# A change to a kernel

A Trainium2 kernel in raw Bass. Each change is traced through the code before it is run; then its result is given, and at the end why.

## The inputs

The reference program's inputs, by name, type and shape:

~~~text
L0_attn_x: float32 [4, 512, 128]
L0_attn_W_in: float32 [128, 128]
L0_attn_b_in: float32 [128]
L0_attn_log_A: float32 [128]
L0_attn_B_vec: float32 [128]
L0_attn_C: float32 [128, 128]
L0_attn_D: float32 [128]
L0_ffn_w_gate: float32 [352, 128]
L0_ffn_w_up: float32 [352, 128]
L0_ffn_w_down: float32 [128, 352]
L1_attn_Wq: float32 [128, 1024]
L1_attn_Wk: float32 [128, 1024]
L1_attn_Wv: float32 [128, 1024]
L1_attn_pre_proj: float32 [16, 16]
L1_attn_post_proj: float32 [16, 16]
L1_attn_mem_k: float32 [16, 16, 64]
L1_attn_mem_v: float32 [16, 16, 64]
L1_attn_Wo: float32 [1024, 128]
L1_attn_bo: float32 [128]
L1_ffn_w12: float32 [8, 256, 128]
L1_ffn_w3: float32 [8, 128, 128]
L1_ffn_shared_w1: float32 [512, 128]
L1_ffn_shared_w2: float32 [512, 128]
L1_ffn_shared_w3: float32 [128, 512]
L1_ffn_router_w: float32 [8, 128]
L1_ffn_expert_bias: float32 [8]
~~~

## The kernel

This version passes the check below. Parts that the changes do not touch are left out, as marked.

~~~python
import concourse.bass as bass
from concourse import mybir
from contextlib import ExitStack
F32 = mybir.dt.float32
I32 = mybir.dt.int32
BF16 = mybir.dt.bfloat16
ALU = mybir.AluOpType
ACT = mybir.ActivationFunctionType
AX = mybir.AxisListType
P = 128
B, T, D = 4, 512, 128
TT = T // P
FI, QB = 352, 16
FCH = [(0, 128), (128, 128), (256, 96)]
H, DH, MEM, TOPK = 16, 64, 16, 64
C = H * DH // P
HD = D + MEM
PART = P // H
PAIRS = P // PART * HD
NE, RH, SH = 8, 128, 4
UNITS = NE + SH
W = MEM + T
NT = [MEM + P * (t + 1) for t in range(TT)]
OFF = [sum(NT[:t]) for t in range(TT)]
STOT = sum(NT)
HEADS = B * H
TURNS = [(t, jt) for jt in range(TT) for t in range(jt, TT)]
DOWN = 2.0 ** -64
HIDDEN = -2.0 ** -4
LOW = -3e38
REST = 0x7FFFFFFF
TWO = 0x40000000
LEAST = 2.0 ** -126
WIN = 8
AIM = TOPK - 0.5
GAIN = 0.7
BELOW = -16.0
SAMPLE = (48, 128)
EPS = 1e-5
def mix_jobs():
    for i in range(2):
        for lo in range(0, PAIRS, 512):
            yield i, lo, min(PAIRS, lo + 512)
    yield 2, 0, 2 * D
def first_on_vector(g):
    return 2 + g % 2
ORDER = [(b, u) for pair in ((0, 1), (2, 3)) for us in (range(SH), range(SH, UNITS)) for b in pair for u in us]
def unit(i):
    return ORDER[i]
def last_unit(b):
    return ORDER.index((b, UNITS - 1))
def mixed_layers_kernel(nc, xT, W_in, b_in, log_A, B_vec, Cm, Dv, w_gate, w_up, w_down, WqT, WkT, WvT,
                        pre, post, memkT, memvT, Wo, bo, w12T, w3T, s1T, s2T, s3T, rwT, ebias, steer, outT):
    ctx = ExitStack()
    with ctx:
        def sb(name, shape, dt=F32):
            return ctx.enter_context(nc.sbuf_tensor(name, shape, dt))
        def pb(name, cols):
            return ctx.enter_context(nc.psum_tensor(name, [P, cols], F32))
        names = {}
        def sem(name):
            if name not in names:
                names[name] = ctx.enter_context(nc.semaphore(name))
            return names[name]
# ... lines 65 to 69 left out
        earlier = sb("earlier", [P, NE, NE])
# ... lines 71 to 91 left out
        AT, G = per_head[0][:, :, 0:D], per_head[0][:, :, D:HD]
        Bw, UmT = per_head[1][:, :, 0:D], per_head[1][:, :, D:HD]
        um_turned = sb("um_turned", [P, H, MEM])
        heads_store = [nc.dram_tensor(f"heads_store{i}", [P, H * HD], F32, kind="Internal").ap() for i in range(2)]
        mixed_store = [nc.dram_tensor(f"mixed_store{i}", [P, PAIRS], F32, kind="Internal").ap() for i in range(2)]
# ... lines 97 to 108 left out
        rstd = sb("rstd", [P, B * TT])
        hsilu = sb("hsilu", [P, 2, FI])
        qmax = sb("qmax", [P, TT * FI // QB])
        qrec = sb("qrec", [P, TT * FI // QB])
        turned = sb("turned", [P, 7, T])
        hqT = turned[:, 0:6, :].rearrange("p (a k) n -> p a k n", a=2)
        diag = turned[:, 0:B, :]
        diag3 = [turned[:, i, :] for i in (6, 0, 1, 2)]
        Y = [sb(f"Y{i}", [P, W]) for i in range(2)]
        U_st = [turned[:, 3 + i, :].rearrange("p (t d) -> p t d", t=TT) for i in range(2)]
        PT = turned[:, 0:3, :].rearrange("p i n -> p (i n)")[:, 0:P * len(TURNS)]
        mem_w = sb("mem_w", [P, TT, H, MEM])
        memT = turned[:, 5:7, :]
        Sx = [sb(f"Sx{i}", [P, TT, W]) for i in range(2)]
        Ex = [sb(f"Ex{i}", [P, TT, W]) for i in range(2)]
        h_tok = [x[:, :, :].rearrange("p t n -> p (t n)")[:, 0:TT * FI].rearrange("p (t f) -> p t f", t=TT) for x in Sx + Ex]
        work = sb("work", [P, TT, W])
        qe = work[:, :, :].rearrange("p t n -> p (t n)")[:, 0:TT * FI]
        mixed_flat = mixed[:, :]
        def tiles_of(flat):
            return [flat[:, OFF[t]:OFF[t] + NT[t]] for t in range(TT)]
        y = [tiles_of(mixed_flat[:, STOT * i:STOT * i + STOT]) for i in range(2)]
        near = tiles_of(mixed_flat[:, 2 * STOT:3 * STOT])
        steer_s = sb("steer_s", [P, 12, TT])
        size = [sb(f"size{i}", [P, TT]) for i in range(2)]
        cf = [sb(f"cf{i}", [P, 5, TT]) for i in range(2)]
        moved = sb("moved", [P, TT])
        nthr = [[sb(f"nthr{i}_{k}", [P, TT]) for k in range(2)] for i in range(2)]
        spread = sb("spread", [P, TT, P])
        above = sb("above", [P, TT])
        signs = sb("signs", [P, TT])
        least = sb("least", [P, 1])
        over = [sb(f"over{i}", [P, TT]) for i in range(2)]
        unread = [sb(f"unread{i}", [P, STOT], BF16) for i in range(3)]
        away = sb("away", [P, TT])
        away2 = sb("away2", [P, TT])
        flips = sb("flips", [P, TT], I32)
        odd2 = sb("odd2", [P, 2 * WIN])
        top = sb("top", [P, TT, WIN])
        further = sb("further", [P, TT, WIN])
        pick = sb("pick", [P, TT, 2 * WIN])
        vk_far = sb("vk_far", [P, TT])
        picked_top = sb("picked_top", [P, TT, WIN])
        vk = sb("vk", [P, TT])
        yk = sb("yk", [P, TT])
        hits = sb("hits", [1, 2 + TT], I32)
        top_all = sb("top_all", [P, 8])
        rmax = [sb(f"rmax{i}", [P, TT]) for i in range(2)]
        nmax = [sb(f"nmax{i}", [P, TT]) for i in range(2)]
        rsum = sb("rsum", [P, TT])
        rinv = [sb(f"rinv{i}", [P, TT]) for i in range(2)]
        RT = B * TT
        score = sb("score", [P, RT, NE])
        sbias = sb("sbias", [P, RT, NE])
        cmpg = Sx[0][:, :, :].rearrange("p t n -> p (t n)")[:, 0:TT * NE * NE].rearrange("p (t a c) -> p t a c", t=TT, a=NE)
        cmpe = Sx[1][:, :, :].rearrange("p t n -> p (t n)")[:, 0:TT * NE * NE].rearrange("p (t a c) -> p t a c", t=TT, a=NE)
        diag4 = [x[:, :, :].rearrange("p t n -> p (t n)")[:, TT * NE * NE + k * T:TT * NE * NE + k * T + T] for x in Sx for k in range(2)]
        rank = sb("rank", [P, TT, NE])
        gate = sb("gate", [P, TT, NE])
        gates = sb("gates", [P, RT, 3 * NE], BF16)
        gT = [x[0:3 * NE, 0:T] for x in unread]
        mo_s = Ex[0][:, 0:2, 0:T]
        mo_h = Ex[1][:, 0:2, 0:T]
        bA = pb("bA", 512)
        bBC = pb("bBC", 1024)
        bE = pb("bE", 512)
        bFGI = pb("bFGI", 1536)
        bF, bG, bI = (bFGI[:, 512 * i:512 * i + 512] for i in range(3))
        bH = pb("bH", 512)
        quad = [bA[:, :], bBC[:, 0:512], bBC[:, 512:1024], bI]
        scores_in = [bA[:, 0:NT[0]], bA[:, OFF[1]:OFF[1] + NT[1]], bBC[:, 0:NT[2]], bBC[:, 512 - MEM:1024]]
        hits_in = bA[0:1, 512 - 2 * TT * WIN:512].rearrange("p (t k) -> p t k", t=TT)
        ln4_bank = [bBC[:, 0:512], bBC[:, 512:1024], bA[:, :], bF]
        half_bank = [(bBC[:, 0:512], bI), (bA[:, :], bBC[:, 512:1024])]
        ln3_bank = [bH[:, :], bF, bG, bI]
        octo = quad + [bE[:, :], bF, bG, bH[:, :]]
        block = ctx.enter_context(nc.Block())
        mm = nc.tensor.matmul
        loads = {
            "w_small": [(win_s[:, :], W_in), (c_s[:, :], Cm), (vecs[:, 0:1], b_in), (vecs[:, 1:2], log_A),
                        (vecs[:, 2:3], B_vec), (vecs[:, 3:4], Dv), (vecs[:, 4:5], bo), (steer_s[:, :, :], steer)],
            "w_fp4": [(wg_raw[:, i, 0:2, :], w[0:256, :].rearrange("(c p) d -> p c d", p=P))
                      for i, w in enumerate((w_gate, w_up))]
                     + [(wg_raw[0:96, i, 2, :], w[256:352, :]) for i, w in enumerate((w_gate, w_up))]
                     + [(wd_raw[:, :], w_down)],
            "w_qk": [(wq_s[:, :, :], WqT), (wk_s[:, :, :], WkT), (mk_s[:, :, :], memkT)],
            "w_vo": [(wv_s[:, :, :], WvT), (wo_s[:, :, :], Wo), (mv_s[:, :, :], memvT)],
            "w_mix": [(spread_heads[i][H * k:H * k + H, H * k:H * k + H], w) for i, w in enumerate((pre, post)) for k in range(PART)],
            "w_moe": [(w12_s[:, :, :], w12T), (w3_s[:, :, :], w3T), (s1_s[:, :], s1T), (s2_s[:, :], s2T),
                      (s3_s[:, :, :], s3T), (rw_s[:, :], rwT), (eb_s[:, :], ebias.broadcast_to((P, NE)))],
        }
        LOADED = {k: 16 * len(v) for k, v in loads.items()}
        @block.sync
        def _(sp):
            for b in range(B):
                sp.dma_start(xr[:, b, :], xT[b, :, :]).then_inc(sem(f"x_loaded{b}"), 16)
            for key in ("w_small", "w_qk", "w_fp4", "w_vo", "w_mix"):
                if key == "w_mix":
                    sp.wait_ge(sem("heads_zeroed"), 1)
                for dst, src in loads[key]:
                    sp.dma_start(dst, src).then_inc(sem(key), 16)
            for i in range(2):
                sp.wait_ge(sem("heads_copied"), 6 * i + 6)
                sp.dma_start(heads_store[i], per_head[i][:, :, :].rearrange("p h n -> p (h n)")).then_inc(sem(f"heads_stored{i}"), 16)
            for i in range(2):
                sp.wait_ge(sem(f"heads_stored{i}"), 16)
                for k in range(PART):
                    rows = slice(H * k, H * k + H)
                    sp.dma_start(turned_heads[i][rows, :].rearrange("p (s n) -> p s n", n=HD),
                                 heads_store[i][rows, :].rearrange("s (h n) -> h s n", n=HD)).then_inc(sem(f"heads_turned{i}"), 16)
            for dst, src in loads["w_moe"]:
                sp.dma_start(dst, src).then_inc(sem("w_moe"), 16)
            for i in range(2):
                sp.wait_ge(sem("mix_copied"), 5 * i + 5)
                sp.dma_start(mixed_store[i], turned_heads[i]).then_inc(sem(f"mix_stored{i}"), 16)
                sp.wait_ge(sem(f"mix_stored{i}"), 16)
# ... lines 225 to 232 left out
        def _(pe):
# ... lines 234 to 266 left out
            def means(q, sequences):
                for b in sequences:
                    if q == 0:
                        pe.wait_ge(sem(f"x_loaded{b}"), 16)
                    else:
                        pe.wait_ge(sem("res_ready"), b + 1)
                    mm(quad[b], mean_w[:, :], xr[:, b, :], start=True, stop=True).then_inc(sem("ln_mean"), 1)
            def deviations(q):
                for b in range(B):
                    pe.wait_ge(sem("ln_sq"), B * q + b + 1)
                    for t in range(TT):
                        last = mm(quad[b][:, t:t + 1], sq[:, b, t * P:t * P + P], mean_w[:, 0:1], start=True, stop=True)
                    last.then_inc(sem("ln_var"), 1)
                for b in range(B):
                    pe.wait_ge(sem("ln_diag"), B * q + b + 1)
                    mm(quad[b], ones_w[:, :], diag[:, b, :], start=True, stop=True).then_inc(sem("ln_wide"), 1)
# ... lines 283 to 314 left out
            def gate_up(b, tiles):
                pe.wait_ge(sem("xqT_copied"), b + 1)
                for t in tiles:
                    i = TT * b + t
                    if i >= 2:
                        pe.wait_ge(sem("h_tok_done"), i - 1)
                    mm(quad[i % 2][:, 0:FI], sq[:, b, t * P:t * P + P], guT[:, 0, :], start=True, stop=True)
                    mm(quad[2 + i % 2][:, 0:FI], sq[:, b, t * P:t * P + P], guT[:, 1, :], start=True, stop=True).then_inc(sem("gu_done"), 1)
# ... lines 323 to 334 left out
            def mean3(b):
                pe.wait_ge(sem("res_ready"), B + b + 1)
                mm(ln3_bank[b], mean_w[:, :], xr[:, b, :], start=True, stop=True).then_inc(sem("ln_mean"), 1)
            def var3(b):
                pe.wait_ge(sem("ln_sq"), 2 * B + b + 1)
                for t in range(TT):
                    last = mm(ln3_bank[b][:, t:t + 1], sq[:, b, t * P:t * P + P], mean_w[:, 0:1], start=True, stop=True)
                last.then_inc(sem("ln_var"), 1)
            def wide3(b):
                pe.wait_ge(sem("ln_diag"), 2 * B + b + 1)
                mm(ln3_bank[b], ones_w[:, :], diag3[b], start=True, stop=True).then_inc(sem("ln_wide"), 1)
# ... lines 346 to 358 left out
            def keys(g):
                b, h = divmod(g, H)
                if g >= 4:
                    pe.wait_ge(sem("u_copied"), g - 3)
                elif g:
                    pe.wait_ge(sem("y_copied"), g)
                mm(bE[:, :], AT[:, h, :], xn[:, b, :], start=True, stop=True).then_inc(sem("y_done"), 1)
            def projected(g):
                b, h = divmod(g, H)
                pe.wait_ge(sem("y_copied"), min(g + 4, HEADS))
                for jt in range(TT):
                    done = mm(bE[:, jt * P:jt * P + P], xn[:, b, jt * P:jt * P + P], Bw[:, h, :], start=True, stop=True)
                done.then_inc(sem("projected"), 1)
            def scores(g):
                b, h = divmod(g, H)
                k = Y[g % 2]
                pe.wait_ge(sem("g_staged"), g + 1)
                pe.wait_ge(sem("y_copied"), g + 1)
                if g:
                    pe.wait_ge(sem("fetched"), TT * (g - 1) + 2)
                for t in range(TT):
                    x_t = xn[:, b, t * P:t * P + P]
                    if t == 2 and g:
                        pe.wait_ge(sem("fetched"), TT * g)
                    if t < 3:
                        last = mm(scores_in[t], x_t, k[:, 0:NT[t]], start=True, stop=True)
                    else:
                        mm(scores_in[3][:, 0:MEM], x_t, k[:, 0:MEM], start=True, stop=True).then_inc(sem("s_done"), 1)
                        last = mm(scores_in[3][:, MEM:W], x_t, k[:, MEM:W], start=True, stop=True)
                    if t in (1, 3):
                        last.then_inc(sem("s_done"), 1)
            def turn_weights(g):
                pe.wait_ge(sem("spread_ready"), g + 1)
                for k, (t, jt) in enumerate(TURNS):
                    a = MEM + jt * P
                    last = mm(bFGI[:, k * P:k * P + P], Ex[g % 2][:, t, a:a + P], spread[:, t, :], start=True, stop=True)
                last.then_inc(sem("turned_all"), 1)
            def values(g):
                b, h = divmod(g, H)
                u = U_st[g % 2]
                pe.wait_ge(sem("u_copied"), g + 1)
# ... lines 400 to 408 left out
            def found(g):
                pe.wait_ge(sem("pick_ready"), g + 1)
                mm(hits_in, ones_w[:, 0:1], pick[:, :, :], start=True, stop=True).then_inc(sem("hits_ready"), 1)
            def turn_memory(b):
                pe.wait_ge(sem("mem_ready"), H * (b + 1))
                pe.wait_ge(sem("pt_copied"), H * (b + 1))
                for i in range(2):
                    for t in range(TT):
                        last = nc.tensor.transpose(bFGI[:, i * T + t * P:i * T + t * P + P], mem_w[:, t, 8 * i:8 * i + 8, :], ident[:, :])
                last.then_inc(sem("memT_done"), 1)
            def memory_values(b):
                pe.wait_ge(sem("memT_copied"), b + 1)
                for i in range(2):
                    last = mm(bH[:, :], Um[:, i, :], memT[:, i, :], start=False, stop=i == 1)
                last.then_inc(sem("att_done"), 1)
# ... lines 424 to 452 left out
            def mean4(b):
                pe.wait_ge(sem("sum_taken"), b + 1)
                mm(ln4_bank[b], mean_w[:, :], xr[:, b, :], start=True, stop=True).then_inc(sem("ln_mean"), 1)
            def var4(b):
                pe.wait_ge(sem("ln_sq"), 3 * B + b + 1)
                for t in range(TT):
                    last = mm(ln4_bank[b][:, t:t + 1], sq[:, b, t * P:t * P + P], mean_w[:, 0:1], start=True, stop=True)
                last.then_inc(sem("ln_var"), 1)
            def wide4(b):
                pe.wait_ge(sem("ln_diag"), 3 * B + b + 1)
                mm(ln4_bank[b], ones_w[:, :], diag4[b], start=True, stop=True).then_inc(sem("ln_wide"), 1)
            def route(b):
                pe.wait_ge(sem("ln_out"), 3 * B + b + 1)
                for t in range(TT):
                    last = mm(bE[:, (TT * b + t) * NE:(TT * b + t + 1) * NE], xn[:, b, t * P:t * P + P], rw_s[:, :], start=True, stop=True)
                last.then_inc(sem("route_done"), 1)
            def turn_gates(b):
                pe.wait_ge(sem("gates_ready"), b + 1)
                if b % 2:
                    pe.wait_ge(sem("gT_copied"), b)
                for t in range(TT):
                    last = mm(octo[4][0:3 * NE, t * P:t * P + P], gates[:, TT * b + t, :], ident_h[:, :], start=True, stop=True)
                last.then_inc(sem("gT_done"), 1)
            def up(i):
                b, u = unit(i)
                pe.wait_ge(sem("ln_out"), 3 * B + max(b + 1, min(2 * i + 1, 3)))
                if i >= 2:
                    pe.wait_ge(sem("mo_ready"), i - 1)
                if u >= SH:
                    e = u - SH
                    if e == 0:
                        pe.wait_ge(sem("gT_copied"), 2 * (b // 2) + 2)
                    w1, w2 = w12_s[:, e, 0:RH], w12_s[:, e, RH:2 * RH]
                    mm(octo[4 + i % 2], onehot[:, e, :], gT[b % 2][:, :], start=True, stop=True)
                else:
                    w1, w2 = s1_s[:, u * P:u * P + P], s2_s[:, u * P:u * P + P]
                mm(half_bank[i % 2][0], w1, xn[:, b, :], start=True, stop=True)
                mm(half_bank[i % 2][1], w2, xn[:, b, :], start=True, stop=True).then_inc(sem("mo_up"), 1)
            def down4(i):
                b, u = unit(i)
                if u == 0 and b >= 2:
                    pe.wait_ge(sem("out_ready"), b - 1)
                pe.wait_ge(sem("mo_ready"), i + 1)
                w = s3_s[:, u, :] if u < SH else w3_s[:, u - SH, :]
                last = mm(octo[6 + b % 2], w, mo_h[:, i % 2, :], start=u == 0, stop=u == UNITS - 1)
                last.then_inc(sem("mo_down"), 1)
            for g in range(-2, HEADS + 1):
                if g == 1:
                    pe.wait_ge(sem("ln_out"), 3 * B)
                if 0 <= g - 1:
                    turn_weights(g - 1)
                if g == HEADS:
                    wide4(0)
                    wide4(1)
                    pe.wait_ge(sem("hits_read"), HEADS)
                    mean4(2)
                if 0 <= g < HEADS:
                    found(g)
                    projected(g)
                if 0 <= g - 1:
                    values(g - 1)
                if g and g % H == 0:
                    turn_memory(g // H - 1)
                if 0 <= g + 3 < HEADS:
                    scores(g + 3)
                if g + 4 < HEADS:
                    keys(g + 4)
                if g == -2:
                    mean3(3)
                if g == -1:
                    for b in range(1, B):
                        var3(b)
                    for b in range(1, B):
                        wide3(b)
                if g == HEADS:
                    var4(2)
                    up(0)
                if g and g % H == 0:
                    memory_values(g // H - 1)
                if g == HEADS - 2:
                    pe.wait_ge(sem("fetched"), TT * HEADS)
                    mean4(0)
                    mean4(1)
                if g == HEADS - 1:
                    var4(0)
                    var4(1)
            wide4(2)
            mean4(3)
            for i in range(B * UNITS):
                b, u = unit(i)
                if b % 2 and u == SH - 1:
                    turn_gates(b)
                if i + 1 < B * UNITS:
                    up(i + 1)
                if b % 2 and u == SH - 2:
                    turn_gates(b - 1)
                down4(i)
                if i == 0:
# ... lines 551 to 558 left out
        def _(act):
            cp = ACT.Copy
            jobs = enumerate(mix_jobs())
            def head_copies(i):
                for k in range(2):
                    for half in range(2):
                        act.wait_ge(sem(f"heads_done{half}"), 3 * i + k + 1)
                        nc.scalar.activation(per_head[i][:, 8 * k + half:8 * k + 8:2, 0:D], octo[4 + 2 * half + k].rearrange("p (h d) -> p h d", h=4), cp).then_inc(sem("heads_copied"), 1)
                for half in range(2):
                    act.wait_ge(sem(f"heads_done{half}"), 3 * i + 3)
                    nc.scalar.activation(per_head[i][:, half:H:2, D:HD], octo[4 + 2 * half][:, 0:C * MEM].rearrange("p (h m) -> p h m", h=C), cp).then_inc(sem("heads_copied"), 1)
# ... lines 570 to 580 left out
            def squares(q, sequences):
                for b in sequences:
                    act.wait_ge(sem("ln_xc"), B * q + b + 1)
                    nc.scalar.activation(sq[:, b, :], xc[:, b, :], ACT.Square).then_inc(sem("ln_sq"), 1)
# ... lines 585 to 616 left out
            def silus(b, tiles):
                for i in (TT * b + t for t in tiles):
                    act.wait_ge(sem("gu_done"), i + 1)
                    nc.scalar.activation(hsilu[:, i % 2, :], quad[i % 2][:, 0:FI], ACT.Silu).then_inc(sem("hsilu_ready"), 1)
# ... lines 621 to 627 left out
            def hidden_copies(b):
                banks = (bE, bF, bG) if b < B - 1 else (bF, bG, bI)
                for k, (o, n) in enumerate(FCH):
                    act.wait_ge(sem("hqT_done"), 3 * b + k + 1)
                    nc.scalar.activation(hqT[0:n, b % 2, k, :], banks[k][0:n, :], cp).then_inc(sem("hqT_copied"), 1)
            def key_copy(g):
                act.wait_ge(sem("y_done"), g + 1)
                if g >= 2:
                    act.wait_ge(sem("s_done"), 3 * (g - 1))
                nc.scalar.activation(Y[g % 2][:, MEM:W], bE[:, :], cp).then_inc(sem("y_copied"), 1)
            def first_tally(g):
                act.wait_ge(sem("fetched"), TT * (g + 1))
                act.wait_ge(sem("thr0_ready"), g + 1)
                for t in range(first_on_vector(g), TT):
                    last = nc.scalar.activation(unread[1][:, OFF[t]:OFF[t] + NT[t]], Sx[g % 2][:, t, 0:NT[t]], ACT.Sign, bias=cf[g % 2][:, 0, t:t + 1],
                                                accum_out=above[:, t:t + 1])
                last.then_inc(sem("tallied0_last"), 1)
            def tally(g):
                act.wait_ge(sem("nthr1_ready"), g + 1)
                for t in range(TT):
                    last = nc.scalar.activation(unread[0][:, OFF[t]:OFF[t] + NT[t]], Sx[g % 2][:, t, 0:NT[t]], ACT.Sign, bias=nthr[g % 2][0][:, t:t + 1],
                                                accum_out=signs[:, t:t + 1])
                last.then_inc(sem("tallied"), 1)
            def count(g):
                for t in (3, 2, 1, 0):
                    act.wait_ge(sem("y_ready"), TT * g + 4 - t)
                    last = nc.scalar.activation(unread[2][:, OFF[t]:OFF[t] + NT[t]], y[g % 2][t], ACT.Sign, bias=least[:, :],
                                                accum_out=over[g % 2][:, t:t + 1])
                last.then_inc(sem("counted"), 1)
            def weigh(g):
                if g >= 2:
                    act.wait_ge(sem("turned_all"), g - 1)
                    act.wait_ge(sem("mem_ready"), g - 1)
                act.wait_ge(sem("nmax_ready"), g + 1)
                for t in range(TT):
                    nc.scalar.activation(Ex[g % 2][:, t, 0:NT[t]], Sx[g % 2][:, t, 0:NT[t]], ACT.Exp,
                                         bias=nmax[g % 2][:, t:t + 1], scale=1 / DOWN).then_inc(sem("exp_done"), 1)
            def turned_copy(g):
                act.wait_ge(sem("turned_all"), g + 1)
                if g:
                    act.wait_ge(sem("pv_done"), g)
                nc.scalar.activation(PT, bFGI[:, 0:P * len(TURNS)], cp).then_inc(sem("pt_copied"), 1)
            def value_copy(g):
                act.wait_ge(sem("projected"), g + 1)
                if g >= 2:
                    act.wait_ge(sem("pv_done"), g - 1)
                nc.scalar.activation(U_st[g % 2], bE[:, :].rearrange("p (t d) -> p t d", t=TT), cp).then_inc(sem("u_copied"), 1)
            def memory_copies(b):
                act.wait_ge(sem("memT_done"), b + 1)
                nc.scalar.activation(memT, bFGI[:, 0:2 * T].rearrange("p (i n) -> p i n", i=2), cp).then_inc(sem("memT_copied"), 1)
# ... lines 678 to 694 left out
            def roots(first, end):
                act.wait_ge(sem("ln_inv"), 3 * B + end)
                rows = rstd[:, TT * first:TT * end]
                nc.scalar.activation(rows, rows, ACT.Sqrt).then_inc(sem("ln_root"), 1)
# ... lines 699 to 748 left out
        def _(dve):
            V = nc.vector
            def quant_parts(view, n):
                g = n // QB
                rows = view.shape[0]
                return view.rearrange("p (g k) -> p g k", k=QB), qmax[0:rows, 0:g], qrec[0:rows, 0:g], qe[0:rows, 0:n], (rows, g, QB)
            def quant_scale(view, n):
                blocks, mx, rc, e, whole = quant_parts(view, n)
                V.tensor_reduce(mx, blocks, AX.X, ALU.max, apply_absolute_value=True)
                dve.drain()
                V.tensor_scalar(mx, mx, 1.0 / 6.0, 1e-12, ALU.mult, ALU.max)
                dve.drain()
                V.reciprocal(rc, mx)
                dve.drain()
                V.tensor_scalar(rc, rc, 1.0 - 2.0 ** -23, None, ALU.mult)
                dve.drain()
                V.tensor_tensor(blocks, blocks, rc.unsqueeze(2).broadcast_to(whole), ALU.mult)
                dve.drain()
            def quant_step(view, n):
                blocks, mx, rc, e, whole = quant_parts(view, n)
                V.tensor_scalar(e.bitcast(I32), view.bitcast(I32), 0x7F800000, None, ALU.bitwise_and)
                dve.drain()
                V.tensor_scalar(e, e, 1.0, 1.5 * 2.0 ** 22, ALU.max, ALU.mult)
                dve.drain()
            def quant_round(view, n):
                blocks, mx, rc, e, whole = quant_parts(view, n)
                V.tensor_tensor(view, view, e, ALU.add)
                dve.drain()
                V.tensor_tensor(view, view, e, ALU.subtract)
                dve.drain()
                return V.tensor_tensor(blocks, blocks, mx.unsqueeze(2).broadcast_to(whole), ALU.mult)
            def quantise(view, n):
                quant_scale(view, n)
                quant_step(view, n)
                return quant_round(view, n)
# ... lines 784 to 788 left out
            def centre(q, sequences):
                for b in sequences:
                    dve.wait_ge(sem("ln_mean"), B * q + b + 1)
                    V.tensor_tensor(xc[:, b, :], xr[:, b, :], quad[b], ALU.subtract).then_inc(sem("ln_xc"), 1)
            def deviation(q, b, bank):
                r = rstd[:, TT * b:TT * b + TT]
                dve.wait_ge(sem("ln_var"), B * q + b + 1)
                V.tensor_scalar(r, bank[:, 0:TT], EPS, None, ALU.add)
                dve.drain()
                V.reciprocal(r, r).then_inc(sem("ln_inv"), 1)
            def normed(q, b, bank):
                dve.wait_ge(sem("ln_wide"), B * q + b + 1)
                V.tensor_tensor(xn[:, b, :], xc[:, b, :], bank, ALU.mult).then_inc(sem("ln_out"), 1)
            def scale(q):
                for b in range(B):
                    deviation(q, b, quad[b])
                for b in range(B):
                    normed(q, b, quad[b])
# ... lines 807 to 810 left out
            dve.wait_ge(sem("expA"), 1)
            V.tensor_scalar(negA[:, :], negA[:, :], -1.0, None, ALU.mult)
            dve.drain()
            V.tensor_copy(decay[:, :], negA[:, :].broadcast_to((P, T)))
            dve.drain()
            for b in range(B):
                dve.wait_ge(sem("scan_in_ready"), b + 1)
                V.tensor_tensor_scan(xc[:, b, :], decay[:, :], sq[:, b, :], 0.0, ALU.mult, ALU.add).then_inc(sem("scan_done"), 1)
                V.scalar_tensor_tensor(xr[:, b, :], xn[:, b, :], vecs[:, 3:4], xr[:, b, :], ALU.mult, ALU.add)
            dve.drain()
            for b in range(B):
                dve.wait_ge(sem("y_ssm"), b + 1)
                V.tensor_tensor(xr[:, b, :], xr[:, b, :], octo[4 + b % 3], ALU.add).then_inc(sem("res_ready"), 1)
            def quantise_rows(i):
                quantise(wg_raw[:, i, 0:2, :].rearrange("p c d -> p (c d)"), 2 * D)
                dve.drain()
            def quantise_rest(i):
                quantise(wg_raw[0:96, i, 2, :], D)
                dve.drain()
# ... lines 830 to 841 left out
            def centre4(b):
                dve.wait_ge(sem("ln_mean"), 3 * B + b + 1)
                V.tensor_tensor(xc[:, b, :], xr[:, b, :], ln4_bank[b], ALU.subtract).then_inc(sem("ln_xc"), 1)
            def hidden(b, tiles):
                for t in tiles:
                    i = TT * b + t
                    dve.wait_ge(sem("hsilu_ready"), i + 1)
                    V.tensor_tensor(h_tok[b][:, t, :], hsilu[:, i % 2, :], quad[2 + i % 2][:, 0:FI], ALU.mult).then_inc(sem("h_tok_done"), 1)
# ... lines 850 to 859 left out
            def down_add(b):
                dve.wait_ge(sem("down_done"), b + 1)
                V.tensor_tensor(xr[:, b, :], xr[:, b, :], (bE if b < B - 1 else bH)[:, :], ALU.add).then_inc(sem("res_ready"), 1)
            def centre3(b):
                dve.wait_ge(sem("ln_mean"), 2 * B + b + 1)
                V.tensor_tensor(xc[:, b, :], xr[:, b, :], ln3_bank[b], ALU.subtract).then_inc(sem("ln_xc"), 1)
            for b in range(B):
                h_all, n_all = h_tok[b].rearrange("p t f -> p (t f)"), TT * FI
                dve.drain()
                quant_scale(h_all, n_all)
                if b < B - 1:
                    hidden(b + 1, (0, 1))
                if b == 2:
                    centre3(0)
                if b == B - 1:
                    normed(2, 0, ln3_bank[0])
                quant_step(h_all, n_all)
                if b < B - 1:
                    hidden(b + 1, (2, 3))
                if b:
                    down_add(b - 1)
                if b == 2:
                    deviation(2, 0, ln3_bank[0])
                quant_round(h_all, n_all).then_inc(sem("hq_ready"), 1)
            dve.wait_ge(sem("w_moe"), LOADED["w_moe"])
            dve.wait_ge(sem("masks_ready"), 1)
            def free_for_fetch(g):
                if g >= 2:
                    dve.wait_ge(sem("exp_done"), TT * (g - 1))
                    dve.wait_ge(sem("counted"), g - 1)
            def fetch(g, tiles):
                for t in tiles:
                    if t != 1:
                        dve.wait_ge(sem("s_done"), 3 * g + (1, 0, 2, 3)[t])
                    V.tensor_tensor_reduce(out=Sx[g % 2][:, t, 0:NT[t]], in0=scores_in[t], in1=causal[:, W - NT[t]:W], scale=DOWN, scalar=LOW,
                                           op0=ALU.add, op1=ALU.max, accum_out=rmax[g % 2][:, t:t + 1]).then_inc(sem("fetched"), 1)
            def measure_first(g):
                dve.wait_ge(sem("fetched"), TT * g + 1)
                V.tensor_reduce(size[g % 2][:, 0:1], Sx[g % 2][:, 0, MEM:MEM + SAMPLE[0]], AX.X, ALU.add, apply_absolute_value=True)
            def measure_others(g):
                dve.wait_ge(sem("fetched"), TT * g + 4)
                V.tensor_reduce(size[g % 2][:, 1:TT], Sx[g % 2][:, 1:TT, MEM:MEM + SAMPLE[1]], AX.X, ALU.add,
                                apply_absolute_value=True).then_inc(sem("sized"), 1)
            def tally(g):
                dve.wait_ge(sem("thr0_ready"), g + 1)
                for t in range(first_on_vector(g)):
                    last = V.tensor_scalar(unread[1][:, OFF[t]:OFF[t] + NT[t]], Sx[g % 2][:, t, 0:NT[t]], cf[g % 2][:, 0, t:t + 1], 0.0, ALU.is_ge, ALU.add,
                                           accum_out=above[:, t:t + 1])
                last.then_inc(sem("tallied0"), 1)
            def flip(g):
                dve.wait_ge(sem("counted"), g + 1)
                for t in (3, 2, 1, 0):
                    last = V.tensor_scalar(away[:, t:t + 1], over[g % 2][:, t:t + 1], steer_s[:, 5, t:t + 1], None, ALU.add)
                last.then_inc(sem("away_ready"), 1)
                dve.wait_ge(sem("away_ready"), g + 1)
                V.tensor_scalar(flips[:, :], away[:, :].bitcast(I32), REST, TWO, ALU.bitwise_or, ALU.bitwise_xor).then_inc(sem("flips_ready"), 1)
                dve.wait_ge(sem("flips_ready"), g + 1)
                for t in (3, 2, 1, 0):
                    dve.wait_ge(sem("y_ready"), TT * g + 4 - t)
                    V.tensor_scalar(near[t].bitcast(I32), y[g % 2][t].bitcast(I32), flips[:, t:t + 1], None, ALU.bitwise_xor).then_inc(sem("flipped"), 1)
            def nearest(g, tiles):
                for t in tiles:
                    dve.wait_ge(sem("flipped"), TT * g + 4 - t)
                    last = V.max(top[:, t, :], near[t])
                last.then_inc(sem("topped"), 1)
            def read_hits(g):
                dve.wait_ge(sem("hits_ready"), g + 1)
                with nc.allow_low_precision(reason="whole numbers up to 512"):
                    V.tensor_reduce(hits[:, TT:TT + 1], hits_in[:, :, 0:WIN], AX.XY, ALU.add).then_inc(sem("hits_added"), 1)
                    V.tensor_reduce(hits[:, 0:TT], hits_in, AX.X, ALU.add).then_inc(sem("hits_read"), 1)
            def redo_missed(g):
                dve.wait_ge(sem("hits_added"), g + 1)
                dve.wait_ge(sem("hits_read"), g + 1)
                with dve.If(dve.value_load(hits[0:1, TT:TT + 1]) < TT * P):
                    for t in range(TT):
                        V.match_replace(near[t], top[:, t, :], near[t], LOW)
                    with nc.allow_low_precision(reason="whole numbers up to 512"):
                        V.tensor_reduce(hits[:, TT + 1:TT + 2], hits[:, 0:TT], AX.X, ALU.add)
                    dve.drain()
                    for t in range(TT):
                        V.max(further[:, t, :], near[t])
                    dve.drain()
                    V.tensor_tensor(further[:, :, :], pick[:, :, WIN:2 * WIN], further[:, :, :], ALU.mult)
                    dve.drain()
                    V.tensor_reduce(vk_far[:, :], further[:, :, :], AX.X, ALU.add)
                    dve.drain()
                    V.tensor_tensor(vk[:, :], vk[:, :], vk_far[:, :], ALU.add)
                    dve.drain()
                    V.tensor_tensor(yk[:, :].bitcast(I32), vk[:, :].bitcast(I32), flips[:, :], ALU.bitwise_xor)
                    dve.drain()
                    with dve.If(dve.value_load(hits[0:1, TT + 1:TT + 2]) < TT * P):
                        for t in range(TT):
                            V.tensor_copy(near[t], y[g % 2][t])
                        dve.drain()
                        per_tile = [dve.value_load(hits[0:1, t:t + 1]) for t in range(TT)]
                        with dve.Fori(0, TOPK // WIN):
                            for t in range(TT):
                                with dve.If(per_tile[t] < P):
                                    V.max(top_all[:, :], near[t])
                                    dve.drain()
                                    V.tensor_copy(yk[:, t:t + 1], top_all[:, WIN - 1:WIN])
                                    V.match_replace(near[t], top_all[:, :], near[t], LOW)
                                    dve.drain()
            def keep(g):
                for t in range(TT):
                    dve.wait_ge(sem("exp_done"), TT * g + t + 1)
                    V.scalar_tensor_tensor(Ex[g % 2][:, t, 0:NT[t]], y[g % 2][t], yk[:, t:t + 1], Ex[g % 2][:, t, 0:NT[t]],
                                           ALU.is_ge, ALU.mult, accum_out=rsum[:, t:t + 1]).then_inc(sem("kept"), 1)
                dve.wait_ge(sem("kept"), TT * (g + 1))
                V.reciprocal(rinv[g % 2][:, :], rsum[:, :]).then_inc(sem("p_ready"), 1)
            def take_sum(b):
                dve.wait_ge(sem("att_done"), b + 1)
                V.scalar_tensor_tensor(xr[:, b, :], bH[:, :], vecs[:, 4:5], xr[:, b, :], ALU.add, ALU.add).then_inc(sem("sum_taken"), 1)
            def pick_tops(g):
                dve.wait_ge(sem("pick_ready"), g + 1)
                dve.wait_ge(sem("topped"), 2 * g + 2)
                V.tensor_tensor(picked_top[:, :, :], pick[:, :, 0:WIN], top[:, :, :], ALU.mult).then_inc(sem("top_picked"), 1)
            def add_tops(g):
                dve.wait_ge(sem("top_picked"), g + 1)
                V.tensor_reduce(vk[:, :], picked_top[:, :, :], AX.X, ALU.add).then_inc(sem("vk_ready"), 1)
            def last_kept(g):
                dve.wait_ge(sem("vk_ready"), g + 1)
                V.tensor_tensor(yk[:, :].bitcast(I32), vk[:, :].bitcast(I32), flips[:, :], ALU.bitwise_xor).then_inc(sem("yk_ready"), 1)
            for g in range(-2, HEADS):
                there, coming = 0 <= g, g + 2 < HEADS
                if there:
                    flip(g)
                    nearest(g, (3, 2))
                    nearest(g, (1, 0))
                    if g == 0:
                        for b in range(1, B):
                            normed(2, b, ln3_bank[b])
                    if g > H and g % H == 1:
                        take_sum(g // H - 1)
                    pick_tops(g)
                    read_hits(g)
                    add_tops(g)
                if coming:
                    free_for_fetch(g + 2)
                    fetch(g + 2, (0,))
                if there:
                    last_kept(g)
                if coming:
                    fetch(g + 2, (1, 2))
                    measure_first(g + 2)
                    fetch(g + 2, (3,))
                if there:
                    dve.wait_ge(sem("yk_ready"), g + 1)
                    redo_missed(g)
                if coming:
                    measure_others(g + 2)
                if g == -1:
                    centre3(B - 1)
                    for b in range(1, B):
                        deviation(2, b, ln3_bank[b])
                if there:
                    dve.wait_ge(sem("yk_ready"), g + 1)
                    keep(g)
                if coming:
                    tally(g + 2)
                if g == -2:
                    down_add(B - 1)
                    centre3(1)
                    centre3(2)
                if g == HEADS - 2:
                    centre4(0)
                    centre4(1)
                if g == HEADS - 1:
                    deviation(3, 0, ln4_bank[0])
                    deviation(3, 1, ln4_bank[1])
            def route(b):
                rows = slice(TT * b, TT * b + TT)
                V.tensor_tensor(sbias[:, rows, :], score[:, rows, :], eb_s[:, :].unsqueeze(1).broadcast_to((P, TT, NE)), ALU.add)
                dve.drain()
                other = sbias[:, rows, :].unsqueeze(2).broadcast_to((P, TT, NE, NE))
                mine = sbias[:, rows, :].unsqueeze(3).broadcast_to((P, TT, NE, NE))
                V.tensor_tensor(cmpg, other, mine, ALU.is_gt)
                V.tensor_tensor(cmpe, other, mine, ALU.is_equal)
                dve.drain()
                V.tensor_tensor(cmpe, cmpe, earlier[:, :, :].unsqueeze(1).broadcast_to((P, TT, NE, NE)), ALU.mult)
                dve.drain()
                V.tensor_tensor(cmpg, cmpg, cmpe, ALU.add)
                dve.drain()
                V.tensor_reduce(rank[:, :, :], cmpg, AX.X, ALU.add)
            def weigh_experts(b):
                rows = slice(TT * b, TT * b + TT)
                V.scalar_tensor_tensor(gate[:, :, :], rank[:, :, :], 2.0, score[:, rows, :], ALU.is_lt, ALU.mult)
# ... lines 1047 to 1055 left out
            def add_out(b):
                dve.wait_ge(sem("mo_down"), last_unit(b) + 1)
                V.tensor_tensor(xc[:, b, :], xr[:, b, :], octo[6 + b % 2], ALU.add).then_inc(sem("out_ready"), 1)
            def weigh_half(i):
                b, u = unit(i)
# ... lines 1061 to 1094 left out
        def _(pool):
# ... lines 1096 to 1119 left out
            def stage_memory_keys(g):
                if g >= 2:
                    pool.wait_ge(sem("s_done"), 3 * (g - 1))
                Gp.tensor_copy(Y[g % 2][:, 0:MEM], G[:, g % H, :]).then_inc(sem("g_staged"), 1)
            def first_threshold(g):
                ph = g % 2
                pool.wait_ge(sem("sized"), g + 1)
                if g >= 2:
                    pool.wait_ge(sem("counted"), g - 1)
                Gp.tensor_tensor(cf[ph][:, :, :], size[ph][:, :].unsqueeze(1).broadcast_to((P, 5, TT)), steer_s[:, 6 * ph:6 * ph + 5, :],
                                 ALU.mult).then_inc(sem("thr0_ready"), 1)
                Gp.tensor_scalar(nmax[ph][:, :], rmax[ph][:, :], -1 / DOWN, None, ALU.mult).then_inc(sem("nmax_ready"), 1)
            def second_threshold(g):
                ph = g % 2
                pool.wait_ge(sem("tallied0"), g + 1)
                pool.wait_ge(sem("tallied0_last"), g + 1)
                Gp.tensor_tensor(moved[:, :], above[:, :], cf[ph][:, 2, :], ALU.mult)
                pool.drain()
                Gp.tensor_tensor(nthr[ph][0][:, :], moved[:, :], cf[ph][:, 1, :], ALU.add).then_inc(sem("nthr1_ready"), 1)
                pool.drain()
                Gp.tensor_tensor(cf[ph][:, 4, :], nthr[ph][0][:, :], cf[ph][:, 4, :], ALU.add)
            def third_threshold(g):
                ph = g % 2
                pool.wait_ge(sem("tallied"), g + 1)
                Gp.tensor_tensor(moved[:, :], signs[:, :], cf[ph][:, 3, :], ALU.mult)
                pool.drain()
                Gp.tensor_tensor(nthr[ph][1][:, :], moved[:, :], cf[ph][:, 4, :], ALU.add)
                pool.drain().then_inc(sem("nthr2_ready"), 1)
            def shift(g):
                ph = g % 2
                if g >= 2:
                    pool.wait_ge(sem("kept"), TT * (g - 1))
                for t in (3, 2, 1, 0):
                    Gp.tensor_tensor(y[ph][t], Sx[ph][:, t, 0:NT[t]], nthr[ph][1][:, t:t + 1].broadcast_to((P, NT[t])), ALU.add).then_inc(sem("y_ready"), 1)
            def pick_last(g):
                pool.wait_ge(sem("away_ready"), g + 1)
                Gp.tensor_tensor(away2[:, :], away[:, :], away[:, :], ALU.mult)
                pool.drain()
                Gp.tensor_tensor(pick[:, :, :], odd2[:, :].unsqueeze(1).broadcast_to((P, TT, 2 * WIN)),
                                 away2[:, :].unsqueeze(2).broadcast_to((P, TT, 2 * WIN)), ALU.subtract)
                pool.drain()
                Gp.tensor_scalar(pick[:, :, :], pick[:, :, :], 0.0, None, ALU.is_equal).then_inc(sem("pick_ready"), 1)
            def spread_scale(g):
                b, h = divmod(g, H)
                r = rinv[g % 2]
                pool.wait_ge(sem("p_ready"), g + 1)
                if g:
                    pool.wait_ge(sem("turned_all"), g)
                Gp.tensor_tensor(spread[:, :, :], ident[:, :].unsqueeze(1).broadcast_to((P, TT, P)),
                                 r[:, :].unsqueeze(2).broadcast_to((P, TT, P)), ALU.mult).then_inc(sem("spread_ready"), 1)
                if h == 0 and b:
                    pool.wait_ge(sem("memT_done"), b)
                Gp.tensor_tensor(mem_w[:, :, h, :], Ex[g % 2][:, :, 0:MEM], r[:, :].unsqueeze(2).broadcast_to((P, TT, MEM)), ALU.mult).then_inc(sem("mem_ready"), 1)
            for g in range(-3, HEADS):
                if 0 <= g + 1 < HEADS:
                    second_threshold(g + 1)
                if g >= 0:
                    pick_last(g)
                if g + 3 < HEADS:
                    stage_memory_keys(g + 3)
                if 0 <= g + 1 < HEADS:
                    third_threshold(g + 1)
                    shift(g + 1)
                if 0 <= g + 2 < HEADS:
                    first_threshold(g + 2)
                if g == -1:
                    pool.wait_ge(sem("ln_root"), 1)
                    for b in range(1, B):
                        Gp.tensor_tensor(diag3[b].rearrange("p (t n) -> p t n", t=TT), ident[:, :].unsqueeze(1).broadcast_to((P, TT, P)),
                                         rstd[:, TT * b:TT * b + TT].unsqueeze(2).broadcast_to((P, TT, P)), ALU.mult).then_inc(sem("ln_diag"), 1)
                if g >= 0:
                    spread_scale(g)
            for b in range(B):
                pool.wait_ge(sem("ln_root"), max(b, 1) + 1)
                Gp.tensor_tensor(diag4[b].rearrange("p (t n) -> p t n", t=TT), ident[:, :].unsqueeze(1).broadcast_to((P, TT, P)),
                                 rstd[:, TT * b:TT * b + TT].unsqueeze(2).broadcast_to((P, TT, P)), ALU.mult).then_inc(sem("ln_diag"), 1)
def steering(ph):
    from math import erfc, exp, pi, sqrt
    import numpy as np
    out = np.zeros((P, 6, TT), np.float32)
    for t in range(TT):
        for p in range(P):
            n = MEM + P * t + p + 1
            sigma = sqrt(pi / 2) / SAMPLE[min(t, 1)]
            out[p, 5, t] = NT[t] - 2 * min(n, TOPK) + 1
            if n <= TOPK:
                hidden = -HIDDEN * (SAMPLE[0] - 1 - p)
                out[p, 1, t] = -HIDDEN / 2 / hidden if hidden else -BELOW * sigma
                out[p, 0, t] = -out[p, 1, t]
                continue
            lo, hi = -8.0, 8.0
            for _ in range(60):
                z = (lo + hi) / 2
                lo, hi = (z, hi) if n * erfc(z / sqrt(2)) / 2 > AIM else (lo, z)
            slope = n * exp(-z * z / 2) / sqrt(2 * pi)
            step = sigma / slope
            half = GAIN * step / 2
            if t < first_on_vector(ph):
                out[p, 0:3, t] = z * sigma, AIM * step - z * sigma, -step
            else:
                out[p, 0:3, t] = -z * sigma, (AIM - NT[t] / 2) * step - z * sigma, -step / 2
            out[p, 3:5, t] = -half, half * (2 * AIM - NT[t])
    return out
def kernel(**inputs):
    import numpy as np
    import concourse.bacc as bacc
    from concourse.bass_utils import run_bass_kernel_spmd
    a = {k: np.asarray(v) for k, v in inputs.items()}
    def col(x):
        return x.reshape(-1, 1)
    def chunked(w):
        return w.reshape(-1, P, w.shape[1]).transpose(1, 0, 2)
    def mem(m):
        return m.transpose(0, 2, 1).reshape(C, P, MEM).transpose(1, 0, 2)
    arrays = {
        "xT": a["L0_attn_x"].transpose(0, 2, 1), "W_in": a["L0_attn_W_in"], "b_in": col(a["L0_attn_b_in"]),
# ... lines 1236 to 1247 left out
    for name, v in arrays.items():
        v = np.ascontiguousarray(v)
        feeds[f"in_{name}"] = v
        args.append(nc.dram_tensor(f"in_{name}", v.shape, mybir.dt.from_np(v.dtype), kind="ExternalInput").ap())
    args.append(nc.dram_tensor("outT", (B, D, T), F32, kind="ExternalOutput").ap())
# ... lines 1253 to 1256 left out
~~~

## The check

Each version is built for the chip and then run in the instruction-level simulator with its race detector on. The run must end, and the outputs must be finite and agree with the reference within bounds. A version can fail by a data race, a semaphore race, a deadlock, NaN or inf, wrong values, a read of memory that it has not written, or a refusal by the build. The simulator fills memory that was never written with NaN and refuses most reads of bytes that still belong to an earlier tile.

## Change 1, to the kernel above

~~~diff
--- before.py
+++ after.py
@@ -178,6 +178,8 @@
         quad = [bA[:, :], bBC[:, 0:512], bBC[:, 512:1024], bI]
         scores_in = [bA[:, 0:NT[0]], bA[:, OFF[1]:OFF[1] + NT[1]], bBC[:, 0:NT[2]], bBC[:, 512 - MEM:1024]]
         hits_in = bA[0:1, 512 - 2 * TT * WIN:512].rearrange("p (t k) -> p t k", t=TT)
+        steer_p = bA[:, OFF[2]:OFF[2] + TT]
+        vk_p = bA[:, OFF[2] + TT:OFF[2] + 2 * TT]
         ln4_bank = [bBC[:, 0:512], bBC[:, 512:1024], bA[:, :], bF]
         half_bank = [(bBC[:, 0:512], bI), (bA[:, :], bBC[:, 512:1024])]
         ln3_bank = [bH[:, :], bF, bG, bI]
@@ -504,7 +506,7 @@
                 if g == HEADS:
                     wide4(0)
                     wide4(1)
-                    pe.wait_ge(sem("hits_read"), HEADS)
+                    pe.wait_ge(sem("yk_ready"), HEADS)
                     mean4(2)
                 if 0 <= g < HEADS:
                     found(g)
@@ -907,10 +909,10 @@
                                            accum_out=above[:, t:t + 1])
                 last.then_inc(sem("tallied0"), 1)
             def flip(g):
+                if g + 2 < HEADS:
+                    dve.wait_ge(sem("s_done"), 3 * (g + 2) + 1)
                 dve.wait_ge(sem("counted"), g + 1)
-                for t in (3, 2, 1, 0):
-                    last = V.tensor_scalar(away[:, t:t + 1], over[g % 2][:, t:t + 1], steer_s[:, 5, t:t + 1], None, ALU.add)
-                last.then_inc(sem("away_ready"), 1)
+                V.tensor_tensor(away[:, :], over[g % 2][:, :], steer_p, ALU.add).then_inc(sem("away_ready"), 1)
                 dve.wait_ge(sem("away_ready"), g + 1)
                 V.tensor_scalar(flips[:, :], away[:, :].bitcast(I32), REST, TWO, ALU.bitwise_or, ALU.bitwise_xor).then_inc(sem("flips_ready"), 1)
                 dve.wait_ge(sem("flips_ready"), g + 1)
@@ -942,6 +944,8 @@
                     V.tensor_tensor(further[:, :, :], pick[:, :, WIN:2 * WIN], further[:, :, :], ALU.mult)
                     dve.drain()
                     V.tensor_reduce(vk_far[:, :], further[:, :, :], AX.X, ALU.add)
+                    dve.drain()
+                    V.tensor_tensor(vk[:, :].bitcast(I32), yk[:, :].bitcast(I32), flips[:, :], ALU.bitwise_xor)
                     dve.drain()
                     V.tensor_tensor(vk[:, :], vk[:, :], vk_far[:, :], ALU.add)
                     dve.drain()
@@ -976,12 +980,15 @@
                 V.tensor_tensor(picked_top[:, :, :], pick[:, :, 0:WIN], top[:, :, :], ALU.mult).then_inc(sem("top_picked"), 1)
             def add_tops(g):
                 dve.wait_ge(sem("top_picked"), g + 1)
-                V.tensor_reduce(vk[:, :], picked_top[:, :, :], AX.X, ALU.add).then_inc(sem("vk_ready"), 1)
+                V.tensor_reduce(vk_p, picked_top[:, :, :], AX.X, ALU.add).then_inc(sem("vk_ready"), 1)
             def last_kept(g):
                 dve.wait_ge(sem("vk_ready"), g + 1)
-                V.tensor_tensor(yk[:, :].bitcast(I32), vk[:, :].bitcast(I32), flips[:, :], ALU.bitwise_xor).then_inc(sem("yk_ready"), 1)
+                V.tensor_tensor(yk[:, :].bitcast(I32), vk_p.bitcast(I32), flips[:, :], ALU.bitwise_xor).then_inc(sem("yk_ready"), 1)
             for g in range(-2, HEADS):
                 there, coming = 0 <= g, g + 2 < HEADS
+                if g == 0:
+                    V.tensor_copy(steer_p, steer_s[:, 5, :]).then_inc(sem("steer_moved"), 1)
+                    dve.wait_ge(sem("steer_moved"), 1)
                 if there:
                     flip(g)
                     nearest(g, (3, 2))
@@ -991,8 +998,8 @@
                             normed(2, b, ln3_bank[b])
                     if g > H and g % H == 1:
                         take_sum(g // H - 1)
+                    read_hits(g)
                     pick_tops(g)
-                    read_hits(g)
                     add_tops(g)
                 if coming:
                     free_for_fetch(g + 2)
@@ -1167,12 +1174,17 @@
                     pool.wait_ge(sem("turned_all"), g)
                 Gp.tensor_tensor(spread[:, :, :], ident[:, :].unsqueeze(1).broadcast_to((P, TT, P)),
                                  r[:, :].unsqueeze(2).broadcast_to((P, TT, P)), ALU.mult).then_inc(sem("spread_ready"), 1)
+            def weigh_memory(g):
+                b, h = divmod(g, H)
+                r = rinv[g % 2]
                 if h == 0 and b:
                     pool.wait_ge(sem("memT_done"), b)
                 Gp.tensor_tensor(mem_w[:, :, h, :], Ex[g % 2][:, :, 0:MEM], r[:, :].unsqueeze(2).broadcast_to((P, TT, MEM)), ALU.mult).then_inc(sem("mem_ready"), 1)
             for g in range(-3, HEADS):
                 if 0 <= g + 1 < HEADS:
                     second_threshold(g + 1)
+                if g >= 1:
+                    weigh_memory(g - 1)
                 if g >= 0:
                     pick_last(g)
                 if g + 3 < HEADS:
@@ -1189,6 +1201,7 @@
                                          rstd[:, TT * b:TT * b + TT].unsqueeze(2).broadcast_to((P, TT, P)), ALU.mult).then_inc(sem("ln_diag"), 1)
                 if g >= 0:
                     spread_scale(g)
+            weigh_memory(HEADS - 1)
             for b in range(B):
                 pool.wait_ge(sem("ln_root"), max(b, 1) + 1)
                 Gp.tensor_tensor(diag4[b].rearrange("p (t n) -> p t n", t=TT), ident[:, :].unsqueeze(1).broadcast_to((P, TT, P)),
~~~

### Trace

1. Hunks in order.
 - Names: `steer_p` = bA columns 416:420, `vk_p` = bA columns 420:424.
 - PE, g == HEADS: the wait before `mean4(2)` goes from `hits_read` to `yk_ready`.
 - `flip`: new wait on `s_done`; four adds become one that reads `steer_p`.
 - `redo_missed`: rebuilds `vk` from `yk` and `flips`.
 - `add_tops` writes `vk_p`; `last_kept` reads it.
 - DVE loop, g == 0: `tensor_copy(steer_p, steer_s[:, 5, :])` with `steer_moved`.
 - `read_hits` moves ahead of `pick_tops`.
 - Pool: `mem_w` product split off as `weigh_memory`, run one trip later, after `second_threshold`; a last call follows the loop.

2. Do the columns overlap? NT = 144, 272, 400, 528; OFF = 0, 144, 416, 816. `scores_in[0]` is bA 0:144, `scores_in[1]` 144:416, `hits_in` 448:512. Columns 416:424 are free during the head loop. Matmuls with `start=True` clear written-bits over the bank, not data, as the Trainium skill's PSUM page states, so `steer_p` survives. Other users of bA (gate_up, mean4(2), up(1)) come before or after its use.

3. Legality. Each new DVE instruction has at most one PSUM input: `over + steer_p`, `vk_p xor flips`. PSUM writes are 4-byte float32. Shapes are all [P, 4]. `vk_p` is written by `add_tops` before each read, `steer_p` once before flip(0). Nothing illegal appears.

4. Bank conflict at the copy of g == 0? It is issued before flip(0)'s `s_done` wait, and PE's scores(2), in its trip -1, writes bA once `fetched` reaches 4*1+2 = 6, mid DVE trip -1. Could the two meet? Later in DVE trip -1, `deviation(2, b, ...)` for b = 3 waits `ln_var` >= 8+3+1 = 12. PE raises that in var3(3), issued in trip -1 after `scores(2)` and `keys(3)`. Matmuls complete in program order on TensorE, so scores(2) is finished. PE's next bA write is found(0), which needs `pick_ready` 1, hence `away_ready` 1, raised after the copy. Ordered on both sides.

5. flip(g) reading `steer_p`. The wait is s_done >= 3(g+2)+1. s_done rises by 3 per head, the first rise after tiles 0 and 1, the only score tiles in bA. g=0: 7, scores(2); g=30: 97, scores(32); g=61: 190, scores(63). PE's next bA write is found(g), behind `pick_ready` g+1, behind `pick_last`'s wait for `away_ready` g+1, raised by the very instruction that reads `steer_p`. For g = 62 and 63 there is no wait, but scores(63) was covered by flip(61), and found(61), found(62) by the `hits_ready` waits. mean4(0), mean4(1), var4(0), var4(1) use bBC. Clear of conflict.

6. `vk_p` write and read. `read_hits(g)` now stands first and waits `hits_ready` g+1, so found(g) is over before `add_tops` writes bA. The next writer, scores(g+3), waits fetched >= 4(g+2)+2, raised by fetch of tile 1, after `last_kept(g)` in DVE order; the skill describes that queue as strict FIFO. At g=0: fetched 10, tile 1 of head 2. At g=61 onward no scores remain; found(g+1) needs flip(g+1). At g=63, mean4(2) overwrites bA and waits `yk_ready` 64, which `last_kept(63)` raises. The changed wait covers `last_kept(63)`; `hits_read` 64 is earlier in the same queue.

7. Does the new `s_done` wait close a cycle? scores(g+2) sits in PE trip g-1 and needs fetched 4(g+1)+2 (DVE trip g-1), g_staged g+3 (Pool trip g-1) and y_copied g+3. Preceding found(g-1) and turn_weights(g-2) need Pool work from trips g-1 and g-2. None needs flip(g). For g=0: stage(2) needs s_done 3, scores(0). No cycle in printed lines; part of `values` is left out.

8. `redo_missed`. `yk = vk_p xor flips`, so `yk xor flips` restores the bits. `yk_ready` was awaited before the call, and drains surround the new xor and the add. `vk` in SBUF is written before it is read. `read_hits` needs nothing from `pick_tops`, and `vk_ready`/`top_picked` waits remain. Values are unchanged.

9. `weigh_memory(g-1)` in Pool trip g. `p_ready` g was awaited in spread_scale(g-1). Overwriter of Ex[(g-1)%2]: weigh(g+1), which waits `mem_ready` g, exactly this increment. rinv[(g-1)%2] is rewritten by keep(g+1) after `exp_done` of head g+1, behind the same wait. g=1: weigh(2) waits mem_ready 1. Protected.

10. mem_w. turn_memory(b) waits mem_ready 16(b+1); for b=0 that is weigh_memory(15) in Pool trip 16. PE trip 16 reaches it after found(16), which already waits for `pick_last(16)`, later in that Pool trip. Head 16's write waits memT_done 1 in Pool trip 17; PE reaches that in trip 16. Final: weigh_memory(63) follows the loop, h=15, no memT wait; turn_memory(3) sees 64.

11. A cycle through ACT? weigh(g) waits mem_ready g-1, now behind second_threshold(g), which needs `tallied0_last` g+1 from ACT's first_tally(g). This would hang only if ACT issued weigh(g) ahead of first_tally(g). The ACT loop order is left out. Both take inputs from first_threshold(g), and weigh(g) additionally needs turned_all g-1. Left open; no printed line shows a failure.

12. Weighing. No printed fault was found. The riskiest access is the unguarded copy into bA at g == 0, closed by `dve.wait_ge(sem("ln_var"), B * q + b + 1)` for b=3 in trip -1, with PE issuing `var3` after `scores(2)`. The residue is the unseen ACT order. The forecast is a pass.

Verdict before the run: it passes the check (chance of passing: 84 in 100).

### Result

The version passed the check. It also gave the right result on a Trainium2 chip.

## Why change 1 passed

A near version failed with a data race:

~~~text
PsumBankConflict: PSUM bank conflict (core 0): PE WRITE(bA) and the earlier DVE READ(bA) both use PSUM bank 0, partitions 0-31, and nothing orders them: the earlier instruction is DVE instruction #277 and engine PE is only synchronized with DVE instructions through #276.
Prior Instruction I-6248 : DVE TensorTensor wait:S[vk_ready]>=1 out=[dt.int32@yk_set:[[4, 128], [1, 4]]] in=[dt.int32@bA_set+420:[[512, 128], [1, 4]], dt.int32@flips_set:[[4, 128], [1, 4]]] op=AluOpType.bitwise_xor  update:S[yk_ready]++1
[cut]
~~~

From that version to this one (the hunks that bear on the fault; 4 others are left out):

~~~diff
--- before.py
+++ after.py
@@ -943,7 +946,9 @@
                     V.tensor_reduce(vk_far[:, :], further[:, :, :], AX.X, ALU.add)
                     dve.drain()
-                    V.tensor_tensor(vk, vk, vk_far[:, :], ALU.add)
+                    V.tensor_tensor(vk[:, :].bitcast(I32), yk[:, :].bitcast(I32), flips[:, :], ALU.bitwise_xor)
                     dve.drain()
-                    V.tensor_tensor(yk[:, :].bitcast(I32), vk.bitcast(I32), flips[:, :], ALU.bitwise_xor)
+                    V.tensor_tensor(vk[:, :], vk[:, :], vk_far[:, :], ALU.add)
+                    dve.drain()
+                    V.tensor_tensor(yk[:, :].bitcast(I32), vk[:, :].bitcast(I32), flips[:, :], ALU.bitwise_xor)
                     dve.drain()
                     with dve.If(dve.value_load(hits[0:1, TT + 1:TT + 2]) < TT * P):
@@ -996,15 +1001,12 @@
                     read_hits(g)
                     pick_tops(g)
+                    add_tops(g)
                 if coming:
                     free_for_fetch(g + 2)
                     fetch(g + 2, (0,))
                 if there:
-                    add_tops(g)
-                if coming:
-                    fetch(g + 2, (1,))
-                if there:
                     last_kept(g)
                 if coming:
-                    fetch(g + 2, (2,))
+                    fetch(g + 2, (1, 2))
                     measure_first(g + 2)
                     fetch(g + 2, (3,))
~~~

The place most likely to break is `vk_p`, columns 420:424 of bA, the bank that `scores` and `found` write. Semaphores must keep PE off the bank while DVE reads it. After `found(g)`, PE's next bA write is in `scores(g+3)`, released by `pe.wait_ge(sem("fetched"), TT * (g - 1) + 2)`; for head 3 that is 10, raised by the fetch of tile 1 of head 2.

In the near version `fetch(g + 2, (1,))` stood before `last_kept(g)`. The message matches: PE is synchronized through DVE #276, and the unordered read is #277, the xor on bA+420 that waits for `vk_ready` 1. That #276 is that fetch, and that the PE write is from `scores(3)`, is likely; the message names neither.

Here `last_kept(g)` precedes `fetch(g + 2, (1, 2))`, so the increment that frees bA comes after the read in DVE's in-order queue. `redo_missed` still runs after the fetches, but rebuilds its value in SBUF `vk` from `yk` and `flips`, so it reads no bA. At the end, `yk_ready` 64 guards `mean4(2)`.

The rule that two engines must be ordered on a PSUM bank, whatever the columns, comes from the message and the Trainium skill's PSUM page; the order comes from the code. This version also gave the right result on a chip.

The trace in hindsight. The forecast was right. Step 6 decided it: it found that `scores(g+3)` waits for the fetch of tile 1, "after `last_kept(g)` in DVE order", with `fetched` 10 at g = 0, which is the edge the near version lacked. Step 8 covered the `redo_missed` rebuild. Step 12 ranked the copy at g == 0 as riskiest, while the near run broke at the `vk_p` read, already closed in step 6. Steps 7 and 11 left doubts on unprinted parts of `values` and the ACT loop order; the pass shows that no deadlock arises there.

To carry over. When a small value is parked in unused columns of a PSUM bank that another engine writes, find, for each of that engine's writes to the bank, the increment that releases it, and check that every read of the parked value either is issued no later than the compute instruction of the reading engine that carries it, or waits for that write to finish.
